# A change to a kernel

A Trainium2 kernel in raw Bass. Each change is traced through the code before it is run; then its result is given, and at the end why.

## The inputs

From the reference program:

~~~python
kernel_name = 'mk_gnn_ffn_d2_gnn_r8_1fa3ff'
~~~

The reference program's inputs, by name, type and shape:

~~~text
x: float32 [3750, 512]
src: int32 [60000]
dst: int32 [60000]
edge_type_8: int32 [60000]
edge_weight: float32 [60000]
L0_gnn_Wfc: float32 [8, 64, 512]
L0_gnn_Wa: float32 [8, 128]
L0_gnn_w1: float32 [256, 512]
L0_gnn_b1: float32 [256]
L0_gnn_w2: float32 [512, 256]
L0_gnn_b2: float32 [512]
L0_gnn_ln_g: float32 [512]
L0_gnn_ln_b: float32 [512]
L0_ffn_gate_weight: float32 [512, 16]
L0_ffn_w1: float32 [16, 512, 512]
L0_ffn_b1: float32 [16, 512]
L0_ffn_w2: float32 [16, 512, 512]
L0_ffn_b2: float32 [16, 512]
L1_gnn_W: float32 [512, 512]
L1_gnn_a_src: float32 [8, 64]
L1_gnn_a_dst: float32 [8, 64]
L1_gnn_et_emb: float32 [8, 8]
L1_gnn_ln_gamma: float32 [512]
L1_gnn_ln_beta: float32 [512]
L1_ffn_Wr: float32 [8, 512]
L1_ffn_br: float32 [8]
L1_ffn_W1: float32 [8, 512, 256]
L1_ffn_b1: float32 [8, 256]
L1_ffn_W2: float32 [8, 256, 512]
L1_ffn_b2: float32 [8, 512]
~~~

## The kernel

This version passes the check below. Parts that the changes do not touch are left out, as marked.

~~~python
from contextlib import ExitStack
import concourse.bass as bass
from concourse import mybir
F32 = mybir.dt.float32
BF16 = mybir.dt.bfloat16
I32 = mybir.dt.int32
ALU = mybir.AluOpType
ACT = mybir.ActivationFunctionType
AX = mybir.AxisListType.X
P = 128
N = 3750
D = 512
KC = D // P
NT = -(-N // P)
NPAD = NT * P
H, DH = 8, 64
E = 60000
CH = 16
GE = 256
J = GE // P
GC = 15
CL = GC * GE
EPAD = CH * CL
NG = EPAD // GE
NGR = -(-E // GE)
SB = 2 * GE
TBLK = 4
HT = NT // 2
# ... lines 29 to 35 stand in the diff
TB = 3
NB = NT // TB
BT = TB * P
DFF0 = 256
E0 = 16
CAP = N // E0 * 2
# ... lines 42 to 46 left out
CB = 6
# ... lines 48 to 52 left out
        self.eng, self.sem, self.base, self.k, self.i, self.per = eng, sem, 0, 0, None, 0
    def enter(self, i, per):
        self.base, self.k, self.i, self.per = self.base + self.k, 0, i, per
    def leave(self, rounds):
        assert self.k == self.per, (self.k, self.per)
        self.base, self.k, self.i = self.base + rounds * self.per, 0, None
# ... lines 59 to 65 left out
def wait_here(eng, sem, value, passed):
    eng.wait_ge(sem, value)
    eng.sem_inc(passed, 1)
def bcast_last(ap, n):
    return ap.unsqueeze(len(ap.shape)).to_broadcast([*ap.shape, n])
class Core:
    pass
def setup(k, I):
    nc = k.nc
    with ExitStack() as ctx:
        sem = lambda n: nc.alloc_semaphore(name="setup_" + n)
        sb = lambda n, s, d: ctx.enter_context(nc.sbuf_tensor("setup_" + n, s, d))
        loaded, x_padded, dve_done, pe_done, chain_sem, pool_chain = (
            sem("loaded"), sem("x_padded"), sem("dve_done"), sem("pe_done"), sem("chain"), sem("pool_chain"))
# ... lines 80 to 91 left out
        first = sb("first", [P, NT], F32)
# ... lines 93 to 98 left out
        g256 = sb("g256", [P, NGR - 1], F32)
        cmp = sb("cmp", [P, NGR - 1], F32)
# ... lines 101 to 106 stand in the diff
        src_i = sb("src_i", [P, NG * J], I32)
# ... lines 108 to 113 stand in the diff
        with nc.Block() as block:
            @block.sync
            def _(sp):
# ... lines 117 to 120 left out
                sp.dma_start(k.src_groups[:, :], I["src_groups"]).then_inc(loaded, 16)
                sp.dma_start(k.src_chunks[:, :], I["src_chunks"]).then_inc(loaded, 16)
                sp.wait_ge(d_zeroed, 1)
                sp.dma_start(k.first_scores.rearrange("(p r) h -> p (r h)", p=P), zeros[:, :]).then_inc(table_stored, 16)
# ... lines 125 to 128 left out
            def _(pool):
# ... lines 130 to 136 left out
                g.affine_select(out=k.ident[:, :], in_=k.ident[:, :], compare_op=ALU.not_equal, fill=1.0, base=0,
                                pattern=[[-1, P]], channel_multiplier=1)
                chain(g.memset(k.before[:, :], 1.0))
                g.affine_select(out=k.before[:, :], in_=k.before[:, :], compare_op=ALU.is_gt, fill=0.0, base=0,
                                pattern=[[1, P]], channel_multiplier=-1)
                g.iota(k.iota[:, :], pattern=[[1, P]], base=0, channel_multiplier=0, allow_small_or_imprecise_dtypes=True)
                g.iota(k.tile_iota[:, :], pattern=[[1, NT]], base=0, channel_multiplier=0, allow_small_or_imprecise_dtypes=True)
                g.iota(dump[:, :], pattern=[[P, NT]], base=EPAD, channel_multiplier=1, allow_small_or_imprecise_dtypes=True)
# ... lines 145 to 150 stand in the diff
                chain(g.iota(shifts[:, :], pattern=[[-1, 30]], base=29, channel_multiplier=0))
        with nc.Block() as block:
            @block.sync
            def _(sp):
                sp.wait_ge(parts_ready, 1)
                sp.dma_start(k.src_lo.rearrange("(p n) -> p n", p=P), part[:, 0, :]).then_inc(parts_stored, 16)
                sp.dma_start(k.src_hi.rearrange("(p n) -> p n", p=P), part[:, 1, :]).then_inc(parts_stored, 16)
                sp.wait_ge(parts_stored, 32)
            @block.vector
            def _(dve):
                v = nc.vector
                chain = Chain(dve, chain_sem)
# ... lines 163 to 201 left out
                chain(v.tensor_tensor(dump[:, :], dump[:, :], empty[:, :], ALU.mult))
                chain(v.tensor_tensor(first[:, :], dump[:, :], first[:, :], ALU.add))
# ... lines 204 to 220 stand in the diff
                    pe.wait_ge(onehots_ready, b + 1)
                    for t in range(TO):
# ... lines 223 to 228 left out
def layer_stats(k, name):
    nc = k.nc
    with ExitStack() as ctx:
        sem = lambda n: nc.alloc_semaphore(name=name + n)
        chain_sem, var_ready, std_ready = sem("chain"), sem("var_ready"), sem("std_ready")
        bn = ctx.enter_context(nc.sbuf_tensor(name + "bn", [P, NT, 6], F32))
        std = ctx.enter_context(nc.sbuf_tensor(name + "std", [P, NT], F32))
# ... lines 236 to 248 left out
            def _(act):
                act.wait_ge(var_ready, 1)
                nc.scalar.activation(std[:, :], k.mv[:, :, 1], ACT.Sqrt, bias=k.eps[:, 0:1]).then_inc(std_ready, 1)
# ... lines 252 to 256 left out
        sem = lambda n: nc.alloc_semaphore(name=name + n)
        sb = lambda n, s, d: ctx.enter_context(nc.sbuf_tensor(name + n, s, d))
# ... lines 259 to 264 left out
        loaded, chain_sem, hn_ready, hn_turned, hn_t_ready, z_ready, z_copied, z_scored, z_stored, z_free, s_stored = (
            sem("loaded"), sem("chain"), sem("hn_ready"), sem("hn_turned"), sem("hn_t_ready"), sem("z_ready"),
            sem("z_copied"), sem("z_scored"), sem("z_stored"), sem("z_free"), sem("s_stored"))
# ... lines 268 to 343 left out
def edge_softmax(k, name, layer, I):
    nc = k.nc
    slope = 0.01 if layer == 0 else 0.2
    with ExitStack() as ctx:
        sem = lambda n: nc.alloc_semaphore(name=name + n)
        sb = lambda n, s, d: ctx.enter_context(nc.sbuf_tensor(name + n, s, d))
        e = sb("e", [P, CL], F32)
        d = sb("d", [P, CL], F32)
        same_prev = sb("same_prev", [P, CL], F32)
        same_next = sb("same_next", [P, CL], F32)
# ... lines 354 to 356 left out
        NR = 4
        lo_row = sb("lo_row", [P, NR, SB], BF16)
        hi_row = sb("hi_row", [P, NR, SB], BF16)
        onehot = sb("onehot", [P, 2, SB], F32)
        masked = sb("masked", [P, 2, 2, SB], F32)
# ... lines 362 to 368 stand in the diff
        rows = sb("rows", [H, 2, CH], F32)
        carry = sb("carry", [H, CH + 2], F32)
        back = sb("back", [P, CH], F32)
        init = sb("init", [P, 1], F32)
        scattered, loaded, meta, chain_sem, scan_chain, passed = (
            sem("scattered"), sem("loaded"), sem("meta"), sem("chain"), sem("scan_chain"), sem("passed"))
        idx_ready, gathered, g_turned, g_copied = [sem(f"idx_ready{j}") for j in range(J)], [sem(f"gathered{j}") for j in range(J)], sem("g_turned"), sem("g_copied")
        d_loaded, d_turned, d_copied = sem("d_loaded"), sem("d_turned"), sem("d_copied")
        rows_loaded = [sem(f"rows_loaded{n}") for n in range(NR)]
# ... lines 378 to 386 stand in the diff
            with eng.Fori(0, TBLK - 1) as b:
                body(b, 4, 4, False)
            body(TBLK - 1, 2, 3, True)
        with nc.Block() as block:
# ... lines 391 to 452 left out
            def _(pe):
# ... lines 454 to 457 left out
                def body(b, gathers, dsts, last):
                    for c in range(CH + 1):
                        if c < CH:
# ... lines 461 to 470 left out
                            if c % 4 == 3 and c // 4 < dsts:
                                r = c // 4
                                pe.wait_ge(d_loaded, (b * 4 + (r + 1)) * 32)
                                pe.wait_ge(d_copied, b * 4 + (r + 1))
# ... lines 475 to 477 left out
                        if c >= 1:
# ... lines 479 to 481 left out
                            at = HT * H - (c - 1) * H
                            for half in range(2):
                                mm = nc.tensor.matmul(k.ps[2][:, :], k.spread[0:HT * H, at:at + P], masked[0:HT * H, (c - 1) % 2, half, :],
                                                      start=(c == 1 and half == 0), stop=(c == CH and half == 1))
                    mm.then_inc(block_done, 1)
# ... lines 487 to 493 stand in the diff
                def copy_idx(m, j):
                    nc.scalar.copy(idx[:, j, :], k.src_chunks[:, bass.ds((m + G0 * J) * CH, CH)]).then_inc(idx_ready[j], 1)
# ... lines 496 to 498 left out
                load_dst(0)
                def body(b, gathers, dsts, last):
# ... lines 501 to 512 stand in the diff
                    nc.scalar.copy(e[:, bass.ds(b * SB, SB)], k.ps[2][:, :]).then_inc(block_copied, 1)
                blocks(act, body)
        with nc.Block() as block:
            @block.sync
            def _(sp):
                if layer == 1:
                    for c in range(CH):
                        sp.dma_start(t[c * H:(c + 1) * H, :], I["weight_list"][c * CL:(c + 1) * CL].partition_broadcast(H)).then_inc(loaded, 16)
            @block.vector
            def _(dve):
# ... lines 523 to 561 left out
                chain(v.tensor_copy(run_max[:, :], t[:, :]))
                scan(t, d, run_max, True, True)
# ... lines 564 to 688 stand in the diff
        with eng.Fori(0, NB // 2 - 1) as i:
            if chain is not None:
# ... lines 691 to 703 left out
        ins = v.bn_stats(stat[:, j, :], r[:, j, :])
# ... lines 705 to 707 left out
        ins = v.bn_aggr(mv[:, j, :], stat[:, j, :])
# ... lines 709 to 714 left out
        ins = v.tensor_scalar(r[:, j, :], r[:, j, :], mv[:, j, 0:1], std[:, j:j + 1], ALU.subtract, ALU.mult)
# ... lines 716 to 723 left out
def finish_layer0(k, I):
    nc = k.nc
    name = "fin0_"
    with ExitStack() as ctx:
        sem = lambda n: nc.alloc_semaphore(name=name + n)
        sb = lambda n, s, d: ctx.enter_context(nc.sbuf_tensor(name + n, s, d))
        F = DFF0 // P
        passed = sem("passed")
# ... lines 732 to 736 left out
        hn = sb("hn", [P, TB, D], F32)
# ... lines 738 to 744 stand in the diff
        loaded, chain_sem, pool_chain, min_ready, exp_ready, y_ready, y_turned, y_t_ready, h_ready, h_done, o_ready, var_ready, std_ready, scaled, x_added, sums_read = (
            sem(n) for n in ("loaded", "chain", "pool_chain", "min_ready", "exp_ready", "y_ready", "y_turned", "y_t_ready", "h_ready",
                             "h_done", "o_ready", "var_ready", "std_ready", "scaled", "x_added", "sums_read"))
        with nc.Block() as block:
            @block.sync
            def _(sp):
                sp.dma_start(w1[:, :, :], I["L0_gnn_w1T"].rearrange("(c p) n -> p c n", p=P)).then_inc(loaded, 16)
                sp.dma_start(w2[:, :, :], I["L0_gnn_w2T"].rearrange("(c p) n -> p c n", p=P)).then_inc(loaded, 16)
                sp.dma_start(b1[:, :], I["L0_gnn_b1T"]).then_inc(loaded, 16)
                for n, a in enumerate(("L0_gnn_b2", "L0_gnn_ln_g", "L0_gnn_ln_b")):
                    sp.dma_start(rowp[:, n, :], I[a].partition_broadcast(P)).then_inc(loaded, 16)
            @block.gpsimd
            def _(pool):
                chain = Chain(pool, pool_chain)
                def body(n, s, last):
                    add_batch(k, pool, chain, res[:, s], rowp[:, 1, :], rowp[:, 2, :], scaled, n).then_inc(x_added, 1)
                Batches(pool, body, chain, 2)
            @block.vector
            def _(dve):
# ... lines 764 to 769 stand in the diff
                        ins = normalise(k, hn[:, j, :], n * TB + j)
                    chain(ins)
                    for j in range(TB):
                        dve.wait_ge(exp_ready, n * TB + (j + 1))
                        ins = v.scalar_tensor_tensor(ex[:, j, :], k.acc[:, n * TB + j, :], 0.0, ex[:, j, :], ALU.max, ALU.add)
                    chain(ins)
                    dve.wait_ge(y_turned, n * TB + TB)
                    for j in range(TB):
                        ins = v.scalar_tensor_tensor(y[:, j, :], ex[:, j, :], -1.0, hn[:, j, :], ALU.add, ALU.add)
                        ins.then_inc(y_ready, 1)
# ... lines 780 to 784 left out
                def body(n, s, last):
                    if not last:
                        front(n + 1, 1 - s, not (isinstance(n, int) and n + 1 == NB - 1))
                    for j in range(TB):
                        dve.wait_ge(o_ready, n * TB + (j + 1))
                        ins = v.tensor_tensor(res[:, s, j, :], res[:, s, j, :], k.ps[5 + j][:, :], ALU.add)
                    chain(ins)
                    dve.sem_inc(sums_read, 1)
# ... lines 793 to 795 left out
                dve.sem_inc(y_turned, TB)
                dve.sem_inc(sums_read, 1)
# ... lines 798 to 804 stand in the diff
                    act.wait_ge(min_ready, n + 1)
                    for j in range(TB):
                        nc.scalar.activation(ex[:, j, :], ex[:, j, :], ACT.Exp).then_inc(exp_ready, 1)
                def turn(n):
                    for j in range(TB):
                        act.wait_ge(y_turned, n * TB + (j + 1 + TB))
                        nc.scalar.copy(y_t[:, :, j * P:(j + 1) * P], k.ps[j][:, :].rearrange("p (c n) -> p c n", c=KC)).then_inc(y_t_ready, 1)
                def body(n, s, last):
                    if not last:
                        front(n + 1)
                    for f in range(F):
                        act.wait_ge(h_ready, n * F + (f + 1))
                        nc.scalar.activation(h_t[:, f, :], k.ps[3 + f][:, 0:BT], ACT.Relu, bias=b1[:, f:f + 1]).then_inc(h_done, 1)
# ... lines 818 to 848 left out
def finish_layer1(k, I):
    nc = k.nc
    name = "fin1_"
    with ExitStack() as ctx:
        sem = lambda n: nc.alloc_semaphore(name=name + n)
        sb = lambda n, s, d: ctx.enter_context(nc.sbuf_tensor(name + n, s, d))
        passed = sem("passed")
# ... lines 856 to 860 left out
        loaded, chain_sem, pool_chain, var_ready, std_ready, scaled, x_added = (
            sem(n) for n in ("loaded", "chain", "pool_chain", "var_ready", "std_ready", "scaled", "x_added"))
        with nc.Block() as block:
            @block.sync
            def _(sp):
                for n, a in enumerate(("L1_gnn_ln_gamma", "L1_gnn_ln_beta")):
                    sp.dma_start(rowp[:, n, :], I[a].partition_broadcast(P)).then_inc(loaded, 16)
            @block.vector
            def _(dve):
                v = nc.vector
                chain = Chain(dve, chain_sem)
                def front(n, s):
# ... lines 873 to 879 stand in the diff
                    if not last:
                        front(n + 1, 1 - s)
# ... lines 882 to 888 stand in the diff
                def body(n, s, last):
                    add_batch(k, pool, chain, res[:, s], rowp[:, 0, :], rowp[:, 1, :], scaled, n).then_inc(x_added, 1)
                pool.wait_ge(loaded, 32)
                Batches(pool, body, chain, 2)
            @block.scalar
            def _(act):
                Batches(act, lambda n, s, last: batch_std(k, act, mv[:, s, :, 1], std[:, s, :], var_ready, std_ready, n))
def router_logits(k, name, w_dram, n_out, logits, x_rows=False, zero_rows=None):
    nc = k.nc
    with ExitStack() as ctx:
        sem = lambda n: nc.alloc_semaphore(name=name + n)
        sb = lambda n, s, d: ctx.enter_context(nc.sbuf_tensor(name + n, s, d))
# ... lines 901 to 903 left out
        loaded, hn_ready, turned, hn_t_ready, scored, logits_copied, hn_stored, x_stored, x_done = (
            sem(n) for n in ("loaded", "hn_ready", "turned", "hn_t_ready", "scored", "logits_copied", "hn_stored", "x_stored", "x_done"))
# ... lines 906 to 932 left out
                def _(pool):
                    nc.gpsimd.memset(zeros[:, :], 0.0).then_inc(zeroed, 1)
            @block.vector
            def _(dve):
                dve.sem_inc(hn_stored, 1)
                dve.sem_inc(hn_t_ready, TB)
                with dve.Fori(0, NB) as i:
                    if x_rows:
                        dve.wait_ge(hn_stored, i + 1)
                    dve.wait_ge(hn_t_ready, i * TB + TB)
                    for j in range(TB):
                        normalise(k, hn[:, j, :], i * TB + j).then_inc(hn_ready, 1)
            @block.scalar
            def _(act):
                with act.Fori(0, NB) as i:
                    for j in range(TB):
                        act.wait_ge(turned, i * TB + (j + 1))
                        nc.scalar.copy(hn_t[:, j, :], k.ps[j][:, :]).then_inc(hn_t_ready, 1)
                    for j in range(TB):
                        act.wait_ge(scored, i * TB + (j + 1))
                        nc.scalar.copy(logits[:, i * TB + j, :], k.ps[3 + j][:, 0:n_out]).then_inc(logits_copied, 1)
# ... lines 954 to 973 left out
        sem = lambda n: nc.alloc_semaphore(name=name + n)
        sb = lambda n, s, d: ctx.enter_context(nc.sbuf_tensor(name + n, s, d))
# ... lines 976 to 997 left out
        to_act, from_act, to_pe, from_pe, placed_ready, list_summed, list_copied = (
            sem(n) for n in ("to_act", "from_act", "to_pe", "from_pe", "placed_ready", "list_summed", "list_copied"))
# ... lines 1000 to 1069 left out
            def _(act):
                act.wait_ge(to_act, 1)
                nc.scalar.activation(logits[:, :, :], logits[:, :, :], ACT.Exp).then_inc(from_act, 1)
# ... lines 1073 to 1085 left out
            def _(dve):
                v = nc.vector
                dve.sem_inc(list_summed, 2)
                with dve.Fori(0, E0 // 2) as i:
                    for u in range(2):
                        dve.wait_ge(list_summed, i * 2 + (u + 1))
                        at = place[:, :, :].rearrange("p e t -> p (e t)")[:, bass.ds((i * 2 + u) * NT, NT)]
                        v.tensor_tensor(placed[:, u], bcast_last(at, PQ), k.iota_bf[:, 0:PQ].unsqueeze(1).to_broadcast([P, NT, PQ]),
                                        ALU.is_equal).then_inc(placed_ready, 1)
# ... lines 1095 to 1107 left out
            def _(act):
                with act.Fori(0, E0 // 2) as i:
                    for u in range(2):
                        act.wait_ge(list_summed, i * 2 + (u + 3))
                        nc.scalar.copy(listed[:, bass.ds(i * 2 + u, 1), :, :].rearrange("p a q f -> p (a q f)"),
                                       k.ps[u][0:PQ, 0:Q0 * 5]).then_inc(list_copied, 1)
        with nc.Block() as block:
            @block.vector
            def _(dve):
                v = nc.vector
                chain = Chain(dve, c3)
                tok = tmp[0:PQ, 0:E0, 0:Q0]
                chain(v.scalar_tensor_tensor(tok, listed[:, :, :, 1], float(P), listed[:, :, :, 0], ALU.mult, ALU.add))
                v.tensor_copy(k.slot_token[:, :, :], tok)
                chain(v.tensor_tensor(tmp[0:PQ, 0:E0, 4:8], listed[:, :, :, 4], listed[:, :, :, 3], ALU.add))
                chain(v.tensor_tensor(k.slot_gate[:, :, :], tmp[0:PQ, 0:E0, 4:8], listed[:, :, :, 2], ALU.add))
# ... lines 1124 to 1126 left out
    F = I["L0_ffn_w1"].shape[2] // P
    U = 2
    with ExitStack() as ctx:
        sem = lambda n: nc.alloc_semaphore(name=name + n)
        sb = lambda n, s, d: ctx.enter_context(nc.sbuf_tensor(name + n, s, d))
# ... lines 1132 to 1137 left out
        h_t = sb("h_t", [P, F, CAP], F32)
# ... lines 1139 to 1141 left out
        b_loaded, chain_sem, turned, xg_t_ready, h_ready, h_done, y_ready, y_done = (
            sem(n) for n in ("b_loaded", "chain", "turned", "xg_t_ready", "h_ready", "h_done", "y_ready", "y_done"))
        w_loaded = [sem(f"w_loaded{u}") for u in range(U)]
        gathered = [sem(f"gathered{u}") for u in range(U)]
        gather_tok_ready, add_tok_ready, added, added_all, passed = (
            sem("gather_tok_ready"), sem("add_tok_ready"), sem("added"), sem("added_all"), sem("passed"))
# ... lines 1148 to 1262 left out
            def _(sp):
                sp.dma_start(k.x[:, :, :], k.x_rows.rearrange("(t p) d -> p t d", p=P)).then_inc(b_loaded, 16)
                sp.wait_ge(b_loaded, 32)
# ... lines 1266 to 1269 left out
        sem = lambda n: nc.alloc_semaphore(name=name + n)
        sb = lambda n, s, d: ctx.enter_context(nc.sbuf_tensor(name + n, s, d))
# ... lines 1272 to 1293 left out
        idx = sb("idx", [P, 2, 2], I32)
        br_loaded, chain_sem, passed, to_act, from_act, to_pe, from_pe, consts = (
            sem(n) for n in ("br_loaded", "chain", "passed", "to_act", "from_act", "to_pe", "from_pe", "consts"))
        rows_ready, scattered = [sem(f"rows_ready{u}") for u in range(2)], [sem(f"scattered{u}") for u in range(2)]
        slot_free = sem("slot_free")
# ... lines 1299 to 1301 left out
            def _(sp):
                sp.dma_start(br[:, :], I["L1_ffn_br"].partition_broadcast(P)).then_inc(br_loaded, 16)
            @block.gpsimd
            def _(pool):
                g = nc.gpsimd
                g.iota(tile_at[:, :], pattern=[[P, MT]], base=0, channel_multiplier=0, allow_small_or_imprecise_dtypes=True)
                g.iota(dump[:, :], pattern=[[P, 2]], base=MT * P, channel_multiplier=1, allow_small_or_imprecise_dtypes=True).then_inc(consts, 1)
# ... lines 1309 to 1371 left out
            def _(act):
                act.wait_ge(to_act, 1)
                nc.scalar.activation(lg[:, :, :], lg[:, :, :], ACT.Exp).then_inc(from_act, 1)
            @block.tensor
            def _(pe):
                pe.wait_ge(to_pe, 1)
                flat = both[:, :, :].rearrange("p e t -> p (e t)")
                nc.tensor.matmul(k.ps[0][:, 0:E1 * NT], k.before[:, :], flat, start=True, stop=True)
                nc.tensor.matmul(k.ps[1][:, 0:E1 * NT], k.ones[:, :], flat, start=True, stop=True).then_inc(from_pe, 1)
        with nc.Block() as block:
            @block.vector
            def _(dve):
                v = nc.vector
                dve.sem_inc(slot_free, 2)
                with dve.Fori(0, NT // 2) as i:
                    for u in range(2):
                        dve.wait_ge(slot_free, i * 2 + (u + 1))
                        v.tensor_copy(idx[:, u, :], k.token_slots[:, i * 2 + u, :])
                        normalise(k, hn[:, u, :], i * 2 + u).then_inc(rows_ready[u], 1)
            @block.gpsimd
            def _(pool):
                with pool.Fori(0, NT // 2) as i:
                    for u in range(2):
                        wait_here(pool, rows_ready[u], i + 1, passed)
                        for s in range(2):
                            pool.indirect_dma_start(k.slot_in[:, :], bass.IndirectOffsetOnAxis(idx[:, u, s:s + 1], 0),
                                                    hn[:, u, :], None).then_inc(scattered[u], 16)
            @block.sync
            def _(sp):
                with sp.Fori(0, NT // 2) as i:
                    for u in range(2):
                        sp.wait_ge(scattered[u], i * 32 + 32)
                        sp.sem_inc(slot_free, 1)
# ... lines 1405 to 1408 left out
        sem = lambda n: nc.alloc_semaphore(name=name + n)
        sb = lambda n, s, d: ctx.enter_context(nc.sbuf_tensor(name + n, s, d))
# ... lines 1411 to 1417 left out
        h_t = sb("h_t", [P, TB, F1, P], F32)
        y = sb("y", [P, TB, D], F32)
        loaded, turned, x_t_ready, g_ready, h_ready, gelu_done, h_turned, h_t_ready, y_ready, y_done, y_free, y_stored, passed = (
            sem(n) for n in ("loaded", "turned", "x_t_ready", "g_ready", "h_ready", "gelu_done", "h_turned", "h_t_ready",
                             "y_ready", "y_done", "y_free", "y_stored", "passed"))
# ... lines 1423 to 1503 left out
def combine1(k, out):
    nc = k.nc
    name = "combine_"
    with ExitStack() as ctx:
        sem = lambda n: nc.alloc_semaphore(name=name + n)
        sb = lambda n, s, d: ctx.enter_context(nc.sbuf_tensor(name + n, s, d))
        idx = sb("idx", [P, CB, 2], I32)
        yg = sb("yg", [P, CB, 2, D], F32)
        idx_ready, stored, x_done, passed = sem("idx_ready"), sem("stored"), sem("x_done"), sem("passed")
        chain_sem = sem("chain")
        gathered = [sem(f"gathered{j}") for j in range(CB)]
        R = NT // CB
        with nc.Block() as block:
# ... lines 1517 to 1532 left out
            def _(pool):
                with pool.Fori(0, R) as i:
                    for j in range(CB):
                        wait_here(pool, idx_ready, i * CB + (j + 1), passed)
                        for s in range(2):
                            pool.indirect_dma_start(yg[:, j, s, :], None, k.slot_out[:, :],
                                                    bass.IndirectOffsetOnAxis(idx[:, j, s:s + 1], 0)).then_inc(gathered[j], 16)
            @block.sync
            def _(sp):
                with sp.Fori(0, R - 1) as i:
                    sp.wait_ge(x_done, i * CB + CB)
                    sp.dma_start(out[0:(R - 1) * CB * P, :].rearrange("(i j p) d -> i p j d", j=CB, p=P)[i],
                                 k.x[:, bass.ds(i * CB, CB), :]).then_inc(stored, 16)
# ... lines 1546 to 1550 left out
def build(nc, I, out):
    k = Core()
# ... lines 1553 to 1559 stand in the diff
        k.z_rows = dram("z_rows", (NPAD, D))
        k.src_scores = dram("src_scores", (NPAD, H))
        k.first_scores = dram("first_scores", (EPAD + NPAD, H))
# ... lines 1563 to 1567 left out
        k.ident = sb("ident", [P, P], F32)
        k.ones = sb("ones", [P, P], F32)
        k.before = sb("before", [P, P], F32)
        k.iota = sb("iota", [P, P], F32)
# ... lines 1572 to 1579 left out
        k.head_sel_t = sb("head_sel_t", [H, P], F32)
        k.chunk_sel = sb("chunk_sel", [P, CH + 1], F32)
# ... lines 1582 to 1588 stand in the diff
        k.src_chunks = sb("src_chunks", [P, NG * J], I32)
# ... lines 1590 to 1598 left out
        def stage(run, *args):
            with nc.cleanup_on_exit():
                run(k, *args)
        stage(setup, I)
        for layer in range(2):
            w, a_src, a_dst = (("L0_gnn_WfcT", "L0_gnn_a_src", "L0_gnn_a_dst"), ("L1_gnn_WT", "L1_gnn_a_src", "L1_gnn_a_dst"))[layer]
            stage(layer_stats, f"stats_gnn{layer}_")
            stage(project, f"project{layer}_", I[w], I[a_src], I[a_dst])
# ... lines 1607 to 1614 stand in the diff
                stage(choose_tokens, I)
# ... lines 1616 to 1620 left out
def kernel(**inputs):
# ... lines 1622 to 1624 left out
    from concourse.bass_utils import run_bass_kernel_spmd as run
# ... lines 1626 to 1633 stand in the diff
        "dst_list": np.concatenate([np.full(1, -1, dst.dtype), dst, np.full(1, -1, dst.dtype)]),
        "src_list": src,
# ... lines 1636 to 1651 left out
    I = {n: nc.dram_tensor("in_" + n, v.shape, mb.dt.from_np(v.dtype), kind="ExternalInput").ap() for n, v in arrays.items()}
# ... lines 1653 to 1656 left out
~~~

## The check

Each version is built for the chip and then run in the instruction-level simulator with its race detector on. The run must end, and the outputs must be finite and agree with the reference within bounds. A version can fail by a data race, a semaphore race, a deadlock, NaN or inf, wrong values, a read of memory that it has not written, or a refusal by the build. The simulator fills memory that was never written with NaN and refuses most reads of bytes that still belong to an earlier tile.

## Change 1, to the kernel above

~~~diff
--- before.py
+++ after.py
@@ -29,7 +29,10 @@
 STEPS = NGR + NT - 1
 RING = 6
 MS = 3
-LAG = 2
+SLOTS = 8
+NBK = 4
+LATE = 4
+AHEAD = 3
 PAD_DST = NPAD - 1
 EPS = 1e-5
 BIG = 1.0e30
@@ -101,6 +104,9 @@
         kt = sb("kt", [P, NT - 1], F32)
         ones_row = sb("ones_row", [P, NT], F32)
         steps_i = sb("steps_i", [P, 2, STEPS], I32)
+        kg = sb("kg", [P, NT - 1], F32)
+        group_at = sb("group_at", [P, NGR], F32)
+        freed = sb("freed", [P, NGR], F32)
         ck = sb("ck", [P, STEPS], F32)
         q7 = sb("q7", [P, P], F32)
         spread_at = sb("spread_at", [P, HT * H + P], F32)
@@ -108,6 +114,7 @@
         part_i = sb("part_i", [P, 2, NG * J], I32)
         part = sb("part", [P, 2, NG * J], BF16)
         parts_ready, parts_stored = sem("parts_ready"), sem("parts_stored")
+        bounds_ready, freed_chain = sem("bounds_ready"), sem("freed_chain")
         shifts = sb("shifts", [P, 30], I32)
         one_i = sb("one_i", [P, 30], I32)
         NOH = NG * J // TO
@@ -145,6 +152,7 @@
                 g.iota(gate_i[:, :], pattern=[[0, 1]], base=0, channel_multiplier=1)
                 g.iota(kk[:, :], pattern=[[1, STEPS]], base=0, channel_multiplier=0, allow_small_or_imprecise_dtypes=True)
                 g.iota(g256[:, :], pattern=[[GE, NGR - 1]], base=GE, channel_multiplier=0, allow_small_or_imprecise_dtypes=True)
+                g.iota(group_at[:, :], pattern=[[1, NGR]], base=0, channel_multiplier=0, allow_small_or_imprecise_dtypes=True)
                 g.iota(spread_at[:, :], pattern=[[1, HT * H + P]], base=-HT * H, channel_multiplier=0, allow_small_or_imprecise_dtypes=True)
                 g.iota(q7[:, :], pattern=[[0, CH], [1, H]], base=0, channel_multiplier=0, allow_small_or_imprecise_dtypes=True)
                 g.iota(k.node[:, :], pattern=[[P, NT]], base=0, channel_multiplier=1, allow_small_or_imprecise_dtypes=True)
@@ -204,17 +212,28 @@
                 v.tensor_copy(k.first_edge[:, :], first[:, :])
                 for t in range(NT - 1):
                     chain(v.tensor_scalar(cmp[:, :], g256[:, :], incl[:, t:t + 1], 0.0, ALU.is_lt, ALU.add, accum_out=kt[:, t:t + 1]))
+                v.tensor_scalar(freed[:, :], group_at[:, :], 1.0, None, ALU.add)
+                v.tensor_copy(kg[:, :], kt[:, :]).then_inc(bounds_ready, 1)
                 chain(v.tensor_tensor(kt[:, :], kt[:, :], k.tile_iota[:, 0:NT - 1], ALU.add))
                 chain(v.memset(ck[:, :], 0.0))
                 for t in range(NT - 1):
                     chain(v.scalar_tensor_tensor(ck[:, :], kk[:, :], kt[:, t:t + 1], ck[:, :], ALU.is_gt, ALU.add))
                 v.tensor_copy(steps_i[:, 1, :], ck[:, :])
                 v.tensor_scalar(k.neg_base[:, :], ck[:, :], -float(P), None, ALU.mult)
+                v.memset(k.zero_bf[:, :], 0.0)
                 chain(v.tensor_tensor(kk[:, :], kk[:, :], ck[:, :], ALU.subtract))
                 chain(v.tensor_copy(steps_i[:, 0, :], kk[:, :]))
-                v.memset(k.step_table[:, STEPS:STEPS + LAG], 0)
-                v.tensor_copy(k.step_table[:, 0:STEPS], steps_i[0:1, 0, :])
-                chain(v.tensor_copy(k.step_table[:, STEPS + LAG:], steps_i[0:1, 1, :]))
+                v.memset(k.step_tile[:, 0:LATE], 0)
+                v.tensor_copy(k.step_group[:, :], steps_i[0:1, 0, :])
+                chain(v.tensor_copy(k.step_tile[:, LATE:], steps_i[0:1, 1, :]))
+            @block.gpsimd
+            def _(pool):
+                g = nc.gpsimd
+                chain = Chain(pool, freed_chain)
+                pool.wait_ge(bounds_ready, 1)
+                for t in range(NT - 1):
+                    chain(g.scalar_tensor_tensor(freed[:, :], group_at[:, :], kg[:, t:t + 1], freed[:, :], ALU.is_ge, ALU.add))
+                chain(g.tensor_copy(k.group_freed[:, :], freed[0:1, :]))
             @block.tensor
             def _(pe):
                 for b in range(NOH):
@@ -362,7 +381,6 @@
         g_s = sb("g_s", [P, J, CH, H], F32)
         g_d = sb("g_d", [P, J, CH, H], F32)
         idx = sb("idx", [P, J, CH], I32)
-        turned = masked[:, 0, 0, 0:J * P].rearrange("p (j q) -> p j q", j=J)
         et = sb("et", [P, 8], F32)
         pen = sb("pen", [P, 2], F32)
         cc = sb("cc", [P, 2, CH], F32)
@@ -378,9 +396,9 @@
         onehot_ready, selected, mask_done, block_done, block_copied = (
             sem("onehot_ready"), sem("selected"), sem("mask_done"), sem("block_done"), sem("block_copied"))
         to_pe, from_pe, to_act, from_act = sem("to_pe"), sem("from_pe"), sem("to_act"), sem("from_act")
-        back_in, back_pe, back_out = sem("back_in"), sem("back_pe"), sem("back_out")
-        ev = e[:, :].rearrange("q (g p j) -> q g p j", g=GC, j=J)
-        dv = d[:, :].rearrange("q (g p j) -> q g p j", g=GC, j=J)
+        back_pe, back_out = sem("back_pe"), sem("back_out")
+        ev = e[:, :].rearrange("q (g j p) -> q g j p", g=GC, j=J)
+        dv = d[:, :].rearrange("q (g n) -> q g n", g=GC)
         G0 = 2 * TBLK
         n_meta = CH * 3 + (2 * CH if layer == 1 else 0)
         def blocks(eng, body):
@@ -487,7 +505,7 @@
                 blocks(pe, body)
             @block.scalar
             def _(act):
-                first = k.first_scores[0:EPAD].rearrange("(c g p j) h -> g j p c h", c=CH, g=GC, j=J)
+                first = k.first_scores[0:EPAD].rearrange("(c g j p) h -> g j p c h", c=CH, g=GC, j=J)
                 def load_dst(g):
                     for j in range(J):
                         act.dma_start(g_d[:, j, :, :], first[g, j]).then_inc(d_loaded, 16)
@@ -501,12 +519,12 @@
                     for r in range(4):
                         if r < gathers:
                             act.wait_ge(g_turned, b * 4 + (r + 1))
-                            nc.scalar.copy(ev[:, G0 + b * 2 + r // 2, :, r % 2], k.ps[0][:, 0:P]).then_inc(g_copied, 1)
+                            nc.scalar.copy(ev[:, G0 + b * 2 + r // 2, r % 2, :], k.ps[0][:, 0:P]).then_inc(g_copied, 1)
                             if not last:
                                 copy_idx(b * 4 + (r + 2), r % 2)
                         if r < dsts:
                             act.wait_ge(d_turned, b * 4 + (r + 1))
-                            nc.scalar.copy(dv[:, b * 4 + r, :, :], k.ps[1][:, 0:2 * P].rearrange("q (j p) -> q p j", j=J)).then_inc(d_copied, 1)
+                            nc.scalar.copy(dv[:, b * 4 + r, :], k.ps[1][:, 0:2 * P]).then_inc(d_copied, 1)
                             if not (last and r == dsts - 1):
                                 load_dst(b * 4 + (r + 1))
                     act.wait_ge(block_done, b + 1)
@@ -564,125 +582,141 @@
                 if layer == 1:
                     chain(v.tensor_scalar(t[:, :], t[:, :], 0.0, None, ALU.max))
                 v.tensor_tensor(e[:, :], e[:, :], t[:, :], ALU.subtract).then_inc(to_act, 1)
-                dve.wait_ge(from_act, 1)
-                scan(d, same_prev, e, False, False)
-                chain(v.tensor_scalar(t[:, :], same_next[:, :], -1.0, 1.0, ALU.mult, ALU.add))
-                chain(v.tensor_tensor(d[:, :], d[:, :], t[:, :], ALU.mult))
-                scan(t, same_next, d, True, False)
-                if layer == 1:
-                    chain(v.tensor_scalar(t[:, :], t[:, :], 1e-10, None, ALU.add))
-                chain(v.reciprocal(t[:, :], t[:, :]))
-                chain(v.tensor_tensor(e[:, :], e[:, :], t[:, :], ALU.mult))
             @block.scalar
             def _(act):
                 act.wait_ge(to_act, 1)
                 nc.scalar.activation(e[:, :], e[:, :], ACT.Exp).then_inc(from_act, 1)
             @block.tensor
             def _(pe):
-                for n in range(5):
+                for n in range(3):
                     pe.wait_ge(to_pe, 2 * n + 1)
                     nc.tensor.matmul(k.ps[0][0:H, 0:2 * CH], k.head_sel[:, :], cc[:, :, :].rearrange("p a c -> p (a c)"),
                                      start=True, stop=True).then_inc(from_pe, 1)
                     pe.wait_ge(to_pe, 2 * n + 2)
                     nc.tensor.matmul(k.ps[0][:, 0:CH], k.head_sel_t[:, :], rows[:, 0, :], start=True, stop=True).then_inc(from_pe, 1)
         av = k.alpha[:, :].rearrange("p (c g j h) -> p c g j h", c=CH, g=GC, j=J)
-        with nc.Block() as block:
-            @block.vector
-            def _(dve):
-                dve.sem_inc(back_pe, J)
-                with dve.Fori(0, GC) as g:
-                    for j in range(J):
-                        dve.wait_ge(back_pe, g * J + (j + 1))
-                        nc.vector.tensor_copy(turned[:, j, :], ev[:, g, :, j]).then_inc(back_in, 1)
+        TURNS = GC * J
+        TR = 6
+        with nc.Block() as block:
             @block.tensor
             def _(pe):
-                pe.sem_inc(back_out, J)
-                with pe.Fori(0, GC) as g:
-                    for j in range(J):
-                        pe.wait_ge(back_in, g * J + (j + 1))
-                        pe.wait_ge(back_out, g * J + (j + 1))
-                        nc.tensor.transpose(k.ps[j][:, 0:P], turned[:, j, :], k.ident[:, :]).then_inc(back_pe, 1)
+                for n in range(TURNS):
+                    if n >= TR:
+                        pe.wait_ge(back_out, n - TR + 1)
+                    nc.tensor.transpose(k.ps[n % TR][:, 0:P], e[:, n * P:(n + 1) * P], k.ident[:, :]).then_inc(back_pe, 1)
             @block.scalar
             def _(act):
-                with act.Fori(0, GC) as g:
-                    for j in range(J):
-                        act.wait_ge(back_pe, g * J + (j + 1 + J))
-                        nc.scalar.copy(av[:, :, g, j, :], k.ps[j][:, 0:P].rearrange("p (c h) -> p c h", c=CH)).then_inc(back_out, 1)
-def aggregate(k, name):
+                ag = av.rearrange("p c g j h -> p (g j) c h")
+                with act.Fori(0, TURNS // TR) as i:
+                    for u in range(TR):
+                        act.wait_ge(back_pe, i * TR + (u + 1))
+                        nc.scalar.copy(ag[:, i * TR + u, :, :], k.ps[u][:, 0:P].rearrange("p (c h) -> p c h", c=CH)).then_inc(back_out, 1)
+def aggregate(k, name, layer):
     nc = k.nc
     with ExitStack() as ctx:
         sem = lambda n: nc.alloc_semaphore(name=name + n)
         sb = lambda n, s, d: ctx.enter_context(nc.sbuf_tensor(name + n, s, d))
-        idx = sb("idx", [P, RING, J], I32)
         rel = sb("rel", [P, RING, J], F32)
         alp = sb("alp", [P, RING, J * H], F32)
-        zg = sb("zg", [P, RING, J, D], F32)
+        zg = sb("zg", [P, SLOTS, J, D], F32)
         msg = sb("msg", [P, MS, J, D], F32)
         onehot = sb("onehot", [P, MS, J, P], F32)
-        prepared, msg_ready, summed, added, cleared, passed = (
-            sem("prepared"), sem("msg_ready"), sem("summed"), sem("added"), sem("cleared"), sem("passed"))
-        gathered = [sem(f"gathered{r}") for r in range(RING)]
+        prepared, msg_ready, summed, evicted, cleared, chain_sem = (
+            sem("prepared"), sem("msg_ready"), sem("summed"), sem("evicted"), sem("cleared"), sem("chain"))
+        group_ready, slot_free = sem("group_ready"), sem("slot_free")
+        gathered = [sem(f"gathered{r}") for r in range(SLOTS)]
         ROUNDS = STEPS // RING
-        half = NT // 2
+        flat = k.banks[:, :, :].rearrange("p b n -> p (b n)")
+        den = NBK * 512
+        zslots = zg[:, :, :, :].rearrange("p r j d -> p r (j d)")
         with nc.Block() as block:
             @block.scalar
             def _(act):
-                act.sem_inc(msg_ready, RING)
+                def evict(n):
+                    t = act.value_load(k.step_tile[0:1, bass.ds(n, 1)], min_val=0, max_val=NT - 1)
+                    nc.scalar.copy(k.acc_all[:, bass.ds(t, 1), :].rearrange("p a d -> p (a d)"),
+                                   flat[:, bass.ds(((t + (NBK - 1)) & (NBK - 1)) * 512, 512)]).then_inc(evicted, 1)
+                act.wait_ge(cleared, 1)
                 with act.Fori(0, ROUNDS) as i:
                     for r in range(RING):
-                        g = act.value_load(k.step_table[0:1, bass.ds(i * RING + r, 1)], min_val=0, max_val=NGR - 1)
-                        act.wait_ge(msg_ready, i * RING + (r + 1))
-                        nc.scalar.copy(idx[:, r, :], k.src_groups[:, bass.ds(g * J, J)])
+                        g = act.value_load(k.step_group[0:1, bass.ds(i * RING + r, 1)], min_val=0, max_val=NGR - 1)
+                        act.wait_ge(summed, i * RING + (r + 1))
                         nc.scalar.activation(rel[:, r, :], k.dst_groups[:, bass.ds(g * J, J)], ACT.Identity,
                                              bias=k.neg_base[:, bass.ds(i * RING + r, 1)])
                         nc.scalar.copy(alp[:, r, :], k.alpha[:, bass.ds(g * (J * H), J * H)]).then_inc(prepared, 1)
+                        act.wait_ge(summed, i * RING + (r + 2))
+                        evict(i * RING + r)
+                for r in range(LATE):
+                    act.wait_ge(summed, STEPS + r + 2)
+                    evict(STEPS + r)
+                act.wait_ge(summed, STEPS + RING)
+                nc.scalar.copy(k.acc_all[:, NT, :], k.ps[(NT - 1) % NBK]).then_inc(evicted, 1)
+                act.wait_ge(evicted, STEPS + LATE + 1)
             @block.gpsimd
             def _(pool):
-                nc.gpsimd.memset(k.acc[:, half:, :], 0.0).then_inc(cleared, 1)
-                with pool.Fori(0, ROUNDS) as i:
-                    for r in range(RING):
-                        wait_here(pool, prepared, i * RING + (r + 1), passed)
-                        for j in range(J):
-                            pool.indirect_dma_start(zg[:, r, j, :], None, k.z_rows[:, :],
-                                                    bass.IndirectOffsetOnAxis(idx[:, r, j:j + 1], 0)).then_inc(gathered[r], 16)
+                for g in range(NGR):
+                    r = g % SLOTS
+                    if g >= SLOTS:
+                        pool.wait_ge(slot_free, g - SLOTS + 1)
+                    for j in range(J):
+                        n = g * J + j
+                        pool.indirect_dma_start(zg[:, r, j, :], None, k.z_rows[:, :],
+                                                bass.IndirectOffsetOnAxis(k.src_groups[:, n:n + 1], 0)).then_inc(gathered[r], 16)
+            @block.sync
+            def _(sp):
+                def free(n):
+                    steps = sp.value_load(k.group_freed[0:1, n:n + 1], min_val=1, max_val=STEPS)
+                    sp.wait_ge(msg_ready, steps)
+                    sp.sem_inc(slot_free, 1)
+                for g in range(NGR):
+                    sp.wait_ge(gathered[g % SLOTS], (g // SLOTS + 1) * (16 * J))
+                    sp.sem_inc(group_ready, 1)
+                    if AHEAD <= g < AHEAD + NGR - SLOTS:
+                        free(g - AHEAD)
             @block.vector
             def _(dve):
                 v = nc.vector
-                v.memset(k.acc[:, 0:half, :], 0.0)
-                for r in range(LAG):
-                    ins = v.memset(k.ps[RING - LAG + r][:, :], 0.0)
-                ins.then_inc(added, 1)
-                dve.wait_ge(cleared, 1)
-                dve.sem_inc(summed, LAG)
-                def add(table_at, r, steps_summed, adds_done):
-                    n = dve.value_load(k.step_table[0:1, table_at], min_val=0, max_val=NT - 1)
-                    dve.wait_ge(summed, steps_summed)
-                    dve.wait_ge(added, adds_done)
-                    a = k.acc[:, bass.ds(n, 1), :].rearrange("p a d -> p (a d)")
-                    v.tensor_tensor(a, k.ps[r][:, :], a, ALU.add).then_inc(added, 1)
+                v.memset(k.banks[:, 0:NBK, :], 0.0)
+                v.memset(k.ps[NBK], 0.0).then_inc(cleared, 1)
                 with dve.Fori(0, ROUNDS) as i:
                     for r in range(RING):
                         m = r % MS
+                        g = dve.value_load(k.step_group[0:1, bass.ds(i * RING + r, 1)], min_val=0, max_val=NGR - 1)
+                        dve.wait_ge(summed, i * RING + (r + 1 + RING - MS))
                         dve.wait_ge(prepared, i * RING + (r + 1))
                         for j in range(J):
                             v.tensor_scalar(onehot[:, m, j, :], k.iota[:, :], rel[:, r, j:j + 1], None, ALU.is_equal)
-                        dve.wait_ge(gathered[r], i * (16 * J) + 16 * J)
-                        v.tensor_tensor(msg[:, m, :, :].rearrange("p j (h d) -> p (j h) d", h=H),
-                                        zg[:, r, :, :].rearrange("p j (h d) -> p (j h) d", h=H),
+                        dve.wait_ge(group_ready, g + 1)
+                        z = zslots[:, bass.ds(g & (SLOTS - 1), 1), :].rearrange("p a (q d) -> p (a q) d", d=DH)
+                        v.tensor_tensor(msg[:, m, :, :].rearrange("p j (h d) -> p (j h) d", h=H), z,
                                         bcast_last(alp[:, r, :], DH), ALU.mult).then_inc(msg_ready, 1)
-                        add(bass.ds(i * RING + (STEPS + r), 1), (r - LAG) % RING, i * RING + (r + 1), i * RING + (r + 1))
-                for r in range(LAG):
-                    s_ = STEPS + r
-                    add(slice(STEPS + s_, STEPS + s_ + 1), (r - LAG) % RING, s_ + 1, s_ + 1)
-                dve.wait_ge(added, STEPS + LAG + 1)
+                chain = Chain(dve, chain_sem)
+                dve.wait_ge(summed, STEPS + RING)
+                if layer == 0:
+                    chain(v.tensor_scalar(k.den_inv[:, :], k.ps[NBK][:, 0:NT * H], 1e-30, None, ALU.max))
+                else:
+                    chain(v.tensor_scalar(k.den_inv[:, :], k.ps[NBK][:, 0:NT * H], 1e-10, None, ALU.add))
+                chain(v.reciprocal(k.den_inv[:, :], k.den_inv[:, :]))
             @block.tensor
             def _(pe):
-                pe.wait_ge(added, 1)
+                def open_bank(at):
+                    nc.tensor.matmul(flat[:, at], k.zero_bf[:, :], k.zero_bf[:, 0:2], start=True, stop=True, skip_group_check=True)
+                pe.wait_ge(cleared, 1)
+                pe.sem_inc(summed, RING)
+                open_bank(slice(0, 2))
+                open_bank(slice(den, den + 2))
                 with pe.Fori(0, ROUNDS) as i:
                     for r in range(RING):
-                        pe.wait_ge(msg_ready, i * RING + (r + 1 + RING))
+                        m = r % MS
+                        t = pe.value_load(k.step_tile[0:1, bass.ds(i * RING + (r + LATE), 1)], min_val=0, max_val=NT - 1)
+                        pe.wait_ge(evicted, i * RING + (r + LATE - 1))
+                        open_bank(bass.ds(((t + 1) & (NBK - 1)) * 512, 2))
+                        pe.wait_ge(msg_ready, i * RING + (r + 1))
                         for j in range(J):
-                            mm = nc.tensor.matmul(k.ps[r][:, :], onehot[:, r % MS, j, :], msg[:, r % MS, j, :], start=(j == 0), stop=(j == J - 1))
+                            nc.tensor.matmul(flat[:, bass.ds((t & (NBK - 1)) * 512, 512)], onehot[:, m, j, :], msg[:, m, j, :],
+                                             start=False, stop=True, skip_group_check=True)
+                            mm = nc.tensor.matmul(flat[:, bass.ds(t * H + den, H)], onehot[:, m, j, :], alp[:, r, j * H:(j + 1) * H],
+                                                  start=False, stop=True, skip_group_check=True)
                         mm.then_inc(summed, 1)
 class Batches:
     def __init__(self, eng, body, chain=None, per=0):
@@ -738,7 +772,7 @@
         ex = sb("ex", [P, TB, D], F32)
         res = sb("res", [P, 2, TB, D], F32)
         y_t = sb("y_t", [P, KC, BT], F32)
-        h_t = sb("h_t", [P, F, BT], F32)
+        h_t = k.alpha[:, 0:F * BT].rearrange("p (f n) -> p f n", f=F)
         stat = sb("stat", [P, 2, TB, 6], F32)
         mv = sb("mv", [P, 2, TB, 2], F32)
         std = sb("std", [P, 2, TB], F32)
@@ -764,6 +798,8 @@
                 v = nc.vector
                 chain = Chain(dve, chain_sem)
                 def lower(n):
+                    a = k.acc[:, bass.ds(n * TB, TB), :].rearrange("p t (h d) -> p (t h) d", h=H)
+                    chain(v.tensor_tensor(a, a, bcast_last(k.den_inv[:, bass.ds(n * (TB * H), TB * H)], DH), ALU.mult))
                     v.tensor_scalar(ex[:, :, :], k.acc[:, bass.ds(n * TB, TB), :], 0.0, None, ALU.min).then_inc(min_ready, 1)
                 def front(n, s, more):
                     for j in range(TB):
@@ -798,7 +834,7 @@
                 dve.sem_inc(x_added, 2)
                 lower(0)
                 front(0, 0, True)
-                Batches(dve, body, chain, 6)
+                Batches(dve, body, chain, 7)
             @block.scalar
             def _(act):
                 def front(n):
@@ -873,7 +909,8 @@
                     dve.wait_ge(x_added, n + 1)
                     for j in range(TB):
                         ins = normalise(k, res[:, s, j, :], n * TB + j)
-                    chain(ins)
+                    a = k.acc[:, bass.ds(n * TB, TB), :].rearrange("p t (h d) -> p (t h) d", h=H)
+                    chain(v.tensor_tensor(a, a, bcast_last(k.den_inv[:, bass.ds(n * (TB * H), TB * H)], DH), ALU.mult))
                     chain(v.tensor_tensor(res[:, s], res[:, s], k.acc[:, bass.ds(n * TB, TB), :], ALU.add))
                     norm_batch(k, dve, chain, passed, res[:, s], stat[:, s], mv[:, s], var_ready)
                 def body(n, s, last):
@@ -882,7 +919,7 @@
                     scale_batch(k, dve, chain, res[:, s], mv[:, s], std[:, s, :], std_ready, scaled, n)
                 dve.sem_inc(x_added, 2)
                 front(0, 0)
-                Batches(dve, body, chain, 4)
+                Batches(dve, body, chain, 5)
             @block.gpsimd
             def _(pool):
                 chain = Chain(pool, pool_chain)
@@ -1553,7 +1590,8 @@
     k.nc = nc
     with ExitStack() as ctx:
         sb = lambda n, s, d: ctx.enter_context(nc.sbuf_tensor(n, s, d))
-        k.ps = [ctx.enter_context(nc.psum_tensor(f"bank{b}", [P, 512], F32)) for b in range(8)]
+        k.banks = ctx.enter_context(nc.psum_tensor("bank", [P, 8, 512], F32))
+        k.ps = [k.banks[:, b, :] for b in range(8)]
         dram = lambda n, s, d=F32: nc.dram_tensor(n, s, d, kind="Internal").ap()
         k.src_lo = dram("src_lo", (EPAD,), BF16)
         k.src_hi = dram("src_hi", (EPAD,), BF16)
@@ -1582,7 +1620,10 @@
         k.spread = sb("spread", [P, HT * H + P], F32)
         k.half_tile = sb("half_tile", [P, 2], F32)
         k.first_edge = sb("first_edge", [P, NT], I32)
-        k.step_table = sb("step_table", [1, 2 * STEPS + LAG], I32)
+        k.step_group = sb("step_group", [1, STEPS], I32)
+        k.step_tile = sb("step_tile", [1, LATE + STEPS], I32)
+        k.group_freed = sb("group_freed", [1, NGR], I32)
+        k.zero_bf = sb("zero_bf", [P, P], BF16)
         k.neg_base = sb("neg_base", [P, STEPS], F32)
         k.src_groups = sb("src_groups", [P, NG * J], I32)
         k.dst_groups = sb("dst_groups", [P, NG * J], F32)
@@ -1607,8 +1648,10 @@
             with ExitStack() as gnn:
                 k.alpha = gnn.enter_context(nc.sbuf_tensor(f"alpha{layer}", [P, NG * J * H], F32))
                 stage(edge_softmax, f"softmax{layer}_", layer, I)
-                k.acc = gnn.enter_context(nc.sbuf_tensor(f"acc{layer}", [P, NT, D], F32))
-                stage(aggregate, f"aggregate{layer}_")
+                k.acc_all = gnn.enter_context(nc.sbuf_tensor(f"acc{layer}", [P, NT + 1, D], F32))
+                k.acc = k.acc_all[:, 1:, :]
+                k.den_inv = gnn.enter_context(nc.sbuf_tensor(f"den_inv{layer}", [P, NT * H], F32))
+                stage(aggregate, f"aggregate{layer}_", layer)
                 stage(finish_layer0 if layer == 0 else finish_layer1, I)
             stage(layer_stats, f"stats_moe{layer}_")
             if layer == 0:
@@ -1626,8 +1669,8 @@
     a = {n: np.asarray(v) for n, v in inputs.items()}
     pad = lambda v, fill: np.concatenate([v, np.full(EPAD - E, fill, v.dtype)])
     src, dst = pad(a["src"], 0), pad(a["dst"], PAD_DST)
-    by_group = lambda v: v.reshape(CH, GC, P, J).transpose(2, 0, 1, 3).reshape(P, -1)
-    by_chunk = lambda v: v.reshape(CH, GC, P, J).transpose(2, 1, 3, 0).reshape(P, -1)
+    by_group = lambda v: v.reshape(CH, GC, J, P).transpose(3, 0, 1, 2).reshape(P, -1)
+    by_chunk = lambda v: v.reshape(CH, GC, J, P).transpose(3, 1, 2, 0).reshape(P, -1)
     arrays = {
         "x": a["x"],
         "src_groups": by_group(src), "src_chunks": by_chunk(src), "dst_groups": by_group(dst),
~~~

### Trace

1. Hunks in diff order.
   - Constants: LAG goes; SLOTS=8, NBK=4, LATE=4, AHEAD=3.
   - setup: `kg`, `group_at`, `freed`, `bounds_ready`, `freed_chain`, one iota, a Pool part, tables `step_group`, `step_tile`, `group_freed`, `zero_bf`.
   - edge_softmax: `turned` goes; `ev`, `dv`, `first` become j-major; 5 scans become 3; the turn back uses banks 0-5.
   - aggregate: rewritten over `k.banks`, with `slot_free`, `group_ready`, `evicted`, `gathered[8]`.
   - finish_layer0: `h_t` lies in `k.alpha`; `lower` gains a chained multiply; per 6 to 7.
   - finish_layer1: `chain(ins)` replaced by a chained multiply; per 4 to 5.
   - build: one PSUM tensor, `acc_all` [P,31,512], `den_inv`; host layouts become j-major.

2. Setup tables. NGR=235, NT=30, STEPS=264. Tile t ends in group kt[t] at step kt[t]+t, so the last step of group g is g + #{t: kt[t] <= g}. VectorE forms `freed = group_at + 1`, then the Pool adds `group_at is_ge kg[t]` 29 times: that index plus one, with freed[234]=264. `kg` is copied before `kt` is altered, and `bounds_ready` rides on the later of the two DVE instructions. VectorE is strict FIFO, so `freed` is written first. Each Pool pass is chained. Closed.

3. Layout. Is edge order kept? Edge c*3840+g*256+j*128+p sits in e at g*256+j*128+p. `first` reads "(c g j p) h", `ev[:, G0 + b*2 + r//2, r%2, :]` takes turn m=b*4+r, `by_chunk` gives columns (g,j,c) and `by_group` gives (c,g,j). The one-hot path writes `e[:, bass.ds(b * SB, SB)]` in natural order. All agree.

4. Removed scans. Two scans leave the vector part and PE's loop falls from 5 to 3. `from_act` is no longer waited on; Exp on `e` is the last scalar work before the block ends. The printed code crosses blocks in the same way where `listed`, written by the scalar engine, is read in the next block with no wait printed. How a block's exit drains the engines is not printed; nothing here shows a fault.

5. Turn back. TURNS=30, TR=6. At n=6 PE waits `back_out` 1 before bank 0; at n=29 it waits 24, the copy of turn 23 from bank 5. The scalar loop makes 5*6=30 copies, waits 1..30. Every column of alpha is written. Closed.

6. Gather ring. Group 8 waits `slot_free` 1, from free(0) at SP iteration 3; group 234 waits 227. Frees are made for g-3 = 0..226, which is 227. Does SP block itself? At iteration g it has raised `group_ready` to g+1 and waits for messages of group g-3 only, so DVE can proceed. Two groups never share a `gathered` semaphore in flight, since free(g) follows the wait for group g. Closed.

7. Banks. `summed` starts at 6. evict(n) waits n+2, so steps 0..n-5 are complete, and it reads the tile t of step n-4, copying bank (t-1)&3. PE step s waits `evicted` s+3, so while evict(n) runs PE is at most at step n-3, touching banks t, t+1 and t+2 (mod 4). The read bank is t+3: no collision. Trip n=0 reads bank 3, which DVE cleared. A middle trip, n=100: steps 0..95 complete, PE at 96 or 97. Last: step 263 needs 266 evictions, the 264 of the loop plus evict(264), evict(265), which need `summed` 266 and 267, or 260 and 261 steps. No cycle. Tile 29 is copied from bank 1 after `summed` 270. Total 264+4+1=269, as waited.

8. Written bits. `open_bank` is a start matmul over 128 partitions and two columns. By the Trainium skill's PSUM page it clears the bits of the whole bank on the quadrants written. Columns 0-1 then add onto zero and the others overwrite on first use. The bank for t+1 is opened at every step of tile t, before any data of t+1. In bank 4 each tile has its own 8 columns, and every tile has at least one step. Closed.

9. Message slots. DVE waits `summed` n+4, so step n-3 is complete and slot n%3 is free. The scalar engine rewrites `alp` slot r at step n+6 after `summed` n+7, so PE has finished step n. Closed.

10. Denominator. Without edges acc is 0 and the inverse 1e30, giving 0. Each acc tile must be scaled exactly once: layer 0 calls `lower` once per batch, layer 1 scales in `front`, once per batch.

11. finish_layer0's chain count. `lower` previously incremented only `min_ready`; it now has one chained call. One `lower` runs per looped batch, so 6 becomes 7, as in `Batches(dve, body, chain, 7)`. Agreed. `h_t` takes 768 of alpha's 3840 columns, and aggregate is done with alpha.

12. finish_layer1's chain count. Before, `front` had `chain(ins)`, then `chain(v.tensor_tensor(res[:, s], ..., ALU.add))`, then whatever `norm_batch` chains; the body adds `scale_batch`. That passed with 4. Now `chain(ins)` is gone, `chain(v.tensor_tensor(a, a, ..., ALU.mult))` stands in its place, and the add is still chained. One call removed, one added: the count stays 4. `norm_batch` and `scale_batch` are not in the diff. The call now says `Batches(dve, body, chain, 5)`.

13. Does the constant matter? `leave` holds `assert self.k == self.per, (self.k, self.per)`. `Batches` handles the chain at its Fori (`if chain is not None:`); the lines with the exact calls are left out. Whatever multiple of per is passed, the old text met the equality with 4 and the calls per body are the same, so 5 cannot meet it. With two bodies per trip this would be 8 against 10. Layer 0's move from 6 to 7 for one added chained call confirms the meaning. The mismatch is met while the Python code builds the second layer, before any simulation.

14. Is the missing `chain(ins)` also a data fault? The add reads `res` written by normalise with one DVE multiply in between, and that multiply is waited on. The DVE page of the Trainium skill says one intervening op removes the staleness. It is secondary.

15. Space. In finish_layer0 the growth is 2048 + 960 + 256 + 948 - 3072 = 1140 bytes per partition; the total cannot be formed because allocations are left out. Register use by SP's 227 `value_load` calls and the range of `&` expressions rest on the builder and are not judged.

16. Weighing. Aggregate's bank rotation and gather ring hold. The certain fault is finish_layer1's declared five chained instructions against four made, which trips the assertion in `leave` during the build, on every schedule. Were the assertion not reached, the loop's chain base would run ahead of the increments and DVE would hang, but the build should stop first.

Verdict before the run: the build refuses it (chance of passing: 4 in 100).

### Result

The version was refused by the build.

~~~text
ValueError: I-381: Engine Pool is invalid for TensorScalarPtr instruction. Must be DVE. A scalar_tensor_tensor runs only on the Vector engine (DVE), and the compiler refuses the program. Use nc.vector.scalar_tensor_tensor
  line 1643, in build: stage(setup, I)
  line 1642, in stage: run(k, *args)
  line 229, in setup: @block.gpsimd
  line 235, in _: chain(g.scalar_tensor_tensor(freed[:, :], group_at[:, :], kg[:, t:t + 1], freed[:, :], ALU.is_ge, ALU.add))
~~~

## Trying a fix

I-381 refuses the Pool in setup: `chain(g.scalar_tensor_tensor(freed[:, :], group_at[:, :], kg[:, t:t + 1], ...))` becomes a TensorScalarPtr instruction, which only the Vector engine runs. The change's new `@block.gpsimd` part set this off. A repair must form group index plus 1 plus the 29 comparisons on a legal engine. VectorE has the bounds in `kt`, already accumulates `ck` with this operation, and needs no handover through `kg` and `bounds_ready`. The passes must precede the line that adds `k.tile_iota` to `kt`. No other printed Pool call uses this operation. Steps 12 and 13 name a separate fault hidden behind it: finish_layer1 swaps one chained call for another, so its old count of 4 must stand, not 5.

~~~diff
--- before.py
+++ after.py
@@ -105,5 +105,4 @@
         ones_row = sb("ones_row", [P, NT], F32)
         steps_i = sb("steps_i", [P, 2, STEPS], I32)
-        kg = sb("kg", [P, NT - 1], F32)
         group_at = sb("group_at", [P, NGR], F32)
         freed = sb("freed", [P, NGR], F32)
@@ -115,5 +114,4 @@
         part = sb("part", [P, 2, NG * J], BF16)
         parts_ready, parts_stored = sem("parts_ready"), sem("parts_stored")
-        bounds_ready, freed_chain = sem("bounds_ready"), sem("freed_chain")
         shifts = sb("shifts", [P, 30], I32)
         one_i = sb("one_i", [P, 30], I32)
@@ -213,6 +211,8 @@
                 for t in range(NT - 1):
                     chain(v.tensor_scalar(cmp[:, :], g256[:, :], incl[:, t:t + 1], 0.0, ALU.is_lt, ALU.add, accum_out=kt[:, t:t + 1]))
-                v.tensor_scalar(freed[:, :], group_at[:, :], 1.0, None, ALU.add)
-                v.tensor_copy(kg[:, :], kt[:, :]).then_inc(bounds_ready, 1)
+                chain(v.tensor_scalar(freed[:, :], group_at[:, :], 1.0, None, ALU.add))
+                for t in range(NT - 1):
+                    chain(v.scalar_tensor_tensor(freed[:, :], group_at[:, :], kt[:, t:t + 1], freed[:, :], ALU.is_ge, ALU.add))
+                chain(v.tensor_copy(k.group_freed[:, :], freed[0:1, :]))
                 chain(v.tensor_tensor(kt[:, :], kt[:, :], k.tile_iota[:, 0:NT - 1], ALU.add))
                 chain(v.memset(ck[:, :], 0.0))
@@ -227,12 +227,4 @@
                 v.tensor_copy(k.step_group[:, :], steps_i[0:1, 0, :])
                 chain(v.tensor_copy(k.step_tile[:, LATE:], steps_i[0:1, 1, :]))
-            @block.gpsimd
-            def _(pool):
-                g = nc.gpsimd
-                chain = Chain(pool, freed_chain)
-                pool.wait_ge(bounds_ready, 1)
-                for t in range(NT - 1):
-                    chain(g.scalar_tensor_tensor(freed[:, :], group_at[:, :], kg[:, t:t + 1], freed[:, :], ALU.is_ge, ALU.add))
-                chain(g.tensor_copy(k.group_freed[:, :], freed[0:1, :]))
             @block.tensor
             def _(pe):
@@ -920,5 +912,5 @@
                 dve.sem_inc(x_added, 2)
                 front(0, 0)
-                Batches(dve, body, chain, 5)
+                Batches(dve, body, chain, 4)
             @block.gpsimd
             def _(pool):
~~~

The 29 passes now run on the engine the message demands, each chained, before `kt` changes, so the table values stay those of step 2. The extra chained calls stand outside any loop count. With 4 restored, finish_layer1 should meet the assertion. Remaining risks are hidden ones: registers for SP's 227 `value_load` calls, the 1140 bytes of growth in finish_layer0, and expressions with `&` as slice offsets. None is settled by printed lines, so passing is likely rather than sure. Chance of passing: 72 in 100.

The patched version failed with a data race.

~~~text
RaceCondition: Single-core race (core 0)
WRITE(acc0) without proper synchronization with prior op WRITE(acc0) which is Activation instruction #172, but this WRITE is only synchronized with Activation instructions through #169.
Prior Instruction I-2746 : ACT TensorCopy out=[dt.float32@acc0_set:R[Activation_tmp_2761][[15872, 128], [1, 512]]] in=[dt.float32@bank_set:R[Activation_tmp_2755][[4096, 128], [1, 512]]]  update:S[aggregate0_evicted]++1
Current Instruction I-2807 : ACT TensorCopy out=[dt.float32@acc0_set:R[Activation_tmp_2822][[15872, 128], [1, 512]]] in=[dt.float32@bank_set:R[Activation_tmp_2816][[4096, 128], [1, 512]]]  update:S[aggregate0_evicted]++1
~~~

### A second try, on top of the first

The first try's cause was right: I-381 and the build refusal are gone, and aggregate now runs and shows a fault they hid. Activation instruction #172, I-2746, and the later I-2807 both write `acc0` and raise `aggregate0_evicted`; the later is ordered only behind #169. Both are the copy in `evict`, which the change added. While the tile of step n-4 stays the same, `evict(n)` rewrites the tile that `evict(n - 1)` wrote. Its wait for `summed` n+2 covers PE steps 0 to n-5, and step n-5 waited only for `evicted` n-2, so the last two evictions are uncovered. The repair must order each copy behind its predecessor. `evicted` stands at n then, so a wait for n inside `evict` serves loop and tail alike; the final copy writes tile index NT alone.

~~~diff
--- before.py
+++ after.py
@@ -627,4 +627,5 @@
                 def evict(n):
                     t = act.value_load(k.step_tile[0:1, bass.ds(n, 1)], min_val=0, max_val=NT - 1)
+                    act.wait_ge(evicted, n)
                     nc.scalar.copy(k.acc_all[:, bass.ds(t, 1), :].rearrange("p a d -> p (a d)"),
                                    flat[:, bass.ds(((t + (NBK - 1)) & (NBK - 1)) * 512, 512)]).then_inc(evicted, 1)
~~~

Before `evict(n)` exactly n copies have been issued, so the wait needs only the engine's own earlier increments and cannot deadlock. It orders every rewrite of an `acc_all` tile and also the increments that PE counts. At n = 0 it asks for 0 and passes. PE's waits of s+3 and the final 269 are unchanged. The risk left is another unordered pair later in aggregate or the finish stages, such as dynamic bank offsets judged conservatively. Chance of passing: 76 in 100.

The patched version passed the check.

The run confirms the patched version as a whole, though it was not run on a chip; no run tested the return to 4 alone, while the wait in `evict` is all that separates the run that raced from the run that passed. The move to the Vector engine cures the refusal. The wait only quiets the race check: successive evictions that write one tile copy the same finished bank, which PE does not touch meanwhile, so they write the same values in either order. It gives up the Pool's share of setup and any overlap of successive evictions, even those of different tiles.

## Why change 1 failed

The deciding rule comes from the message: the Pool may not run a `scalar_tensor_tensor`. The first of the 29 calls suffices, and `stage(setup, I)` comes before aggregate and both finish stages. Before the change setup issued this operation on the Vector engine only, in the printed lines.

The race run showed a second fault by the check's rule. The check asks that two writes of the same bytes by the scalar engine be ordered by a wait or an explicit drain, directly or through another engine, even when the values are equal. Before the change the Vector engine added into `k.acc` behind `dve.wait_ge(added, adds_done)`, which ordered each update after the last; the waits of the new `evict` left its last two predecessors uncovered.

The 5 in finish_layer1 would by the trace's count have been a further refusal, in a later stage that the first build never reached; no run showed it.

On a chip the refused version has no behaviour, since no program exists; both patches cure their fault for the check.

On a chip. The build refuses this version, so no program exists and nothing reaches a chip.

The trace in hindsight. The forecast was right, but by a wrong cause: step 16 rested it on the `leave` assertion, while the build stopped in setup. Step 2 is where the cause was missed: "Each Pool pass is chained. Closed." tested values and order, and did not ask whether Pool may run the instruction. Step 16's "The certain fault is finish_layer1's declared five chained instructions against four" is false as the first fault, and step 13's last sentence, that the mismatch is met while the second layer is built, is false of this build for the same reason. The count of four in steps 12 and 13 agrees with the patched version's 4, though it rested on left-out lines and 5 was not run with setup mended. Step 7's figures recount, but it did not ask what orders successive scalar copies into one `acc_all` tile, and so step 16's clearing of the bank rotation covered the banks alone; the race run showed the gap. Step 10's inverse of 1e30 holds for layer 0 only: layer 1 adds 1e-10, so its inverse without edges is 1e10, and the product is still 0. Step 4 leaned on unprinted block exits.

To carry over. When a change moves a vector operation to Pool, check first that Pool may run that instruction form, here `scalar_tensor_tensor`, before checking its values and semaphores. Rank build refusals that are met while the Python code builds the stages by the order in which the stages are built. When a copy may write the same tile again, ask what orders it after its predecessor, even on one engine.
